# A change to a kernel

A Trainium2 kernel in raw Bass. Each change is traced through the code before it is run; then its result is given, and at the end why.

## The inputs

From the reference program:

~~~python
kernel_name = 'mk_sandwich_d2_jaxref_r8_45d5af'
~~~

The reference program's inputs, by name, type and shape:

~~~text
L0_attn_x: float32 [1, 2048, 256]
L0_attn_W_d_q: float32 [85, 256]
L0_attn_b_d_q: float32 [85]
L0_attn_q_norm_g: float32 [85]
L0_attn_q_norm_b: float32 [85]
L0_attn_W_u_q: float32 [256, 85]
L0_attn_b_u_q: float32 [256]
L0_attn_W_d_kv: float32 [136, 256]
L0_attn_b_d_kv: float32 [136]
L0_attn_kv_norm_g: float32 [128]
L0_attn_kv_norm_b: float32 [128]
L0_attn_W_u_kv: float32 [384, 128]
L0_attn_b_u_kv: float32 [384]
L0_attn_W_o: float32 [256, 256]
L0_attn_b_o: float32 [256]
L0_ffn_w_gate: int8 [256, 1024]
L0_ffn_w_up: int8 [256, 1024]
L0_ffn_w_down: int8 [1024, 256]
L0_ffn_s_gate: float32 [1024]
L0_ffn_s_up: float32 [1024]
L0_ffn_s_down: float32 [256]
L1_attn_w_qkv: float32 [768, 256]
L1_attn_b_qkv: float32 [768]
L1_attn_w_out: float32 [256, 256]
L1_attn_b_out: float32 [256]
L1_ffn_w_gate: int8 [256, 1024]
L1_ffn_w_up: int8 [256, 1024]
L1_ffn_w_down: int8 [1024, 256]
L1_ffn_s_gate: float32 [1024]
L1_ffn_s_up: float32 [1024]
L1_ffn_s_down: float32 [256]
~~~

## The kernel

This version passes the check below. Parts that the changes do not touch are left out, as marked.

~~~python
from contextlib import ExitStack
from collections import namedtuple
import numpy as np
import concourse.bass as bass
from concourse import mybir
ALU = mybir.AluOpType
ACT = mybir.ActivationFunctionType
AX = mybir.AxisListType
F32 = mybir.dt.float32
BF16 = mybir.dt.bfloat16
F16 = mybir.dt.float16
I8 = mybir.dt.int8
P = 128
T = 2048
C = 256
NT = T // P
KC = C // P
H = 16
DH = C // H
DQ = C // 3
DKV = C // 2
# ... lines 22 to 26 left out
CH = 512
NCH = T // CH
TPC = CH // P
HG = 4
NG = H // HG
Q_PARTS = (0, 0, 0, 1, 1, 2)
K_PARTS = (0, 1, 2, 0, 1, 0)
STACK_RUNS = ((0, 3), (3, 2), (5, 1))
HALF = 2
TH = T // HALF
CPH = NCH // HALF
NSTACK = DH * len(Q_PARTS)
NM = 3
KROWS = NSTACK + NM
VW = DH + 1
MASKED = -3.0e38
SCALE = 1.0 / DH ** 0.5
COLS = {"q_g": 0, "q_b": 1, "kv_g": 2, "kv_b": 3, "b_uq": 4, "b_uq_swap": 6, "b_kn": 8, "b_kr": 9,
        "b_qk1": 10, "s_gate": (14, 30), "s_up": (22, 38),
        "cos": 46, "sin": 48}
NCOLS = 50
ROWS = {"b_down": (0, DQ + DKV), "b_v": ((213, 256), (725, 256)), "b_o": ((469, 256), (981, 256)),
        "s_down": ((1237, 256), (1493, 256))}
NROWS = 1749
PB = 5
# ... lines 52 to 57 stand in the diff
def plan_attention():
    steps = STEP_ORDER
    n_steps = len(steps)
    s_units = [(n, h, r, c) for n, (_, Q) in enumerate(steps) for h in range(HG) for r in range(TPC)
               for c in range(Q + 1)]
    kts = [list(range(TPC * Q, TPC * Q + TPC)) + list(range(TPC * Q)) for _, Q in steps]
    t_list = [(n, i, kt, hp) for n in range(n_steps) for i, kt in enumerate(kts[n]) for hp in range(2)]
    pv_list = [(n, i, kt) for n in range(n_steps) for i, kt in enumerate(kts[n])]
    size = [sum(HG * (TPC * Q + r + 1) for r in range(TPC)) for _, Q in steps]
    upto = [sum(size[:n]) for n in range(n_steps + 1)] + [sum(size)]
    s_done = t_done = 0
    order = []
    pe = dve = act = pool = 0.0
    ring_free = [0.0] * RING
    m_parts, m_rows, evac, exp_end, t_end = {}, {}, {}, {}, {}
    pair_free = [0.0] * 2
    v_free = 0.0
# ... lines 75 to 81 stand in the diff
        if si < len(s_units) and s_units[si][0] < mt + 2:
            g = steps[s_units[si][0]][0]
            if g < 2 or g - 2 in t_end:
                n = t_list[ti][0] if ti < len(t_list) else n_steps - 1
                target = upto[n + 1] + (upto[n + 2] - upto[n + 1]) * (t_done - upto[n]) / size[n] + min(
                    LEAD, (upto[n_steps] - t_done) / LEAD_REST)
                cand.append((2 if s_done < target else 5, max(ring_free[ring % RING], t_end[g - 2] + LOAD_NS if g >= 2 else 0), "S"))
        if pi < len(pv_list) and pi in exp_end:
            n, i, kt = pv_list[pi]
            if i > 0 or n == 0 or n - 1 in evac:
# ... lines 92 to 98 stand in the diff
        pe = max(pe, ready)
        if kind == "S":
            n, h, r, c = s_units[si]
            g, Q = steps[n]
            width = CH if c < Q else P * (r + 1)
            pe += width / 2.4 + 6
            dve = max(dve, pe + PE_LAT) + width / 0.96 + DVE_NS
            ring_free[ring % RING] = dve + SEM_NS
            si += 1
            s_done += width // P
            last = si == len(s_units) or s_units[si][0] != n
            order.append(Step("S", n, g, Q, h=h, r=r, c=c, last=last, ring=ring))
            ring += 1
            if last:
                dve += 150
                pool = max(pool, dve + 100) + 900
                m_parts[n] = pool + 100
        elif kind == "MT":
            g, Q = steps[mt]
# ... lines 118 to 124 left out
        elif kind == "YT":
            g, Q = steps[yt]
# ... lines 127 to 132 left out
        elif kind == "T":
            n, i, kt, hp = t_list[ti]
            g, Q = steps[n]
            diag = kt >= TPC * Q
            off = P * (kt - TPC * Q) if diag else 0
# ... lines 138 to 141 left out
            last = i == len(kts[n]) - 1 and hp == 1
# ... lines 143 to 153 left out
        else:
            n, i, kt = pv_list[pi]
            g, Q = steps[n]
            diag = kt >= TPC * Q
            off = P * (kt - TPC * Q) if diag else 0
            sel_used += diag
            pe += 4 * (CH - off) / 2.4 * 1.08
            last = i == len(kts[n]) - 1
            order.append(Step("PV", n, g, Q, kt=kt, off=off, first=i == 0, last=last, j=pi,
                              sel=sel_used if diag else None))
# ... lines 164 to 168 left out
def build_program(nc, D, out):
    STEPS, ORDER = plan_attention()
    NSTEP = len(STEPS)
    RING_N = sum(1 for o in ORDER if o.ring is not None)
    T_N = sum(1 for o in ORDER if o.kind == "T")
    PV_N = sum(1 for o in ORDER if o.kind == "PV")
    SEL_N = max(o.sel for o in ORDER if o.kind == "PV" and o.sel is not None)
    MT_RING = {o.n: o.ring for o in ORDER if o.kind == "MT"}
    YT_RING = {o.n: o.ring for o in ORDER if o.kind == "YT"}
    LAST_T = {o.g: o.k for o in ORDER if o.kind == "T"}
    LAST_PV = {o.g: o.j for o in ORDER if o.kind == "PV"}
    with ExitStack() as ctx:
        def sb(name, shape, dt):
            return ctx.enter_context(nc.sbuf_tensor(name, shape, dt))
        def sem(name):
            return ctx.enter_context(nc.semaphore(name))
        X = sb("X", [P, NT, C], F32)
# ... lines 186 to 189 left out
        q_stack = sb("q_stack", [P, 2, HALF, HG, TH], BF16)
        k_stack = sb("k_stack", [P, 2, HALF, HG, TH], BF16)
# ... lines 192 to 196 left out
        ident = sb("ident", [P, P], F32)
        zeros = sb("zeros", [1, P], BF16)
        ident_bf = sb("ident_bf", [P, P], BF16)
        causal = sb("causal", [P, CH], F32)
        rem = sb("rem", [P, 2, CH], F32)
        parts = sb("parts", [P, PB, 3, CH], BF16)
        y_chunk = sb("y_chunk", [P, 2, CH], F32)
        m_tile = sb("m_tile", [P, 2, HG * TPC, NCH], F32)
        neg_max = sb("neg_max", [P, 2, HG * TPC], F32)
        m_rem = sb("m_rem", [P, 2, HG * TPC], F32)
        m_parts = sb("m_parts", [P, 2, P], BF16)
        m_rows = sb("m_rows", [NM * HG * TPC, 2, P], BF16)
        recip = sb("recip", [P, TPC, HG], F32)
# ... lines 210 to 214 left out
        ps = ctx.enter_context(nc.psum_tensor("ps", [P, 8, 512], F32))
        XT = region_a[:].rearrange("p (k t) -> p k t", k=KC)
        Y = region_a[:].rearrange("p (i c) -> p i c", i=NT)
        x16 = region_a[:].bitcast(F16).rearrange("p (s k t) -> p s k t", s=2, k=KC)
        V = region_v[:].rearrange("p (i c) -> p i c", i=NT)
        v_stage = region_vst[:].rearrange("p (b i h w) -> p b i h w", b=2, i=NT, h=HG)
        probs = region_p[:].rearrange("p (s h q) -> p s h q", s=SLOTS, h=HG)
# ... lines 222 to 244 left out
        psT = ps[:, 0:4, :].rearrange("p (b h) q -> p b h q", b=2)
        RING0, PV_BANK = 4, 7
# ... lines 247 to 267 left out
        SPLIT = ("u_ps", "hi", "rem", "mid", "lo", "v_ps", "v_sb")
        proj = [Sems("proj0", *SPLIT, "rot", "down_ps", "down_sb", "stat", "var", "std", "rstd", "z", "zt_ps", "zq_sb",
                     "zkv_sb"), Sems("proj1", *SPLIT)]
        parts_stored = [[sem(f"parts_stored{L}{b}") for b in range(PB)] for L in range(2)]
        stack_in = [[sem(f"stack{L}{b}") for b in range(2)] for L in range(2)]
        stack_half = [sem(f"stack_half{L}") for L in range(2)]
        s = Sems("att", "ring_filled", "ring_free", "negmax", "mparts", "t_filled", "exp_done", "selected",
                 "pv_done", "y_evac", "rcp", "v_staged", "v_ones")
        mrows_in = [sem(f"mrows_in{i}") for i in range(2)]
        MROWS_N = 16 * HG * (NSTEP // 2)
        oproj = [Sems(f"oproj{L}", "yt_ps", "yt_sb", "o_ps", "o_sb", "st") for L in range(2)]
        ffn = [Sems(f"ffn{L}", "gu_ps", "gate", "fuse", "rem", "lo", "down", "evac", "st") for L in range(2)]
        UNITS = [
            [(kind, 0, c) for c in range(NCH) for kind in ("kr", "q", "kn")] + [("q", 1, c) for c in range(NCH)],
            [("qk", m, c) for c in range(NCH) for m in (0, 2)] + [("qk", m, c) for c in range(NCH) for m in (1, 3)],
        ]
# ... lines 284 to 289 stand in the diff
            n = VU // (NU - EARLY[L])
            return range((u - EARLY[L]) * n, (u - EARLY[L] + 1) * n)
        def unit_dram(L, u):
            kind, m, c = UNITS[L][u]
            if kind == "qk":
                kind, m = ("q", m) if m < 2 else ("k", m - 2)
            half, ts = c // CPH, slice(c % CPH * CH, (c % CPH + 1) * CH)
            if kind in ("kn", "kr"):
                d = slice(0, DN) if kind == "kn" else slice(DN, DH)
                return D["k_parts0"][half, :, d, :, ts].rearrange("s d h t -> (d h) s t")
            return D["q_parts" if kind == "q" else "k_parts1"][m, half, :, :, :, ts].rearrange("s d h t -> (d h) s t")
        KPH = NT // HALF
# ... lines 302 to 307 left out
        def unit_bias(L, u):
            kind, m, c = UNITS[L][u]
            return {"kr": col("b_kr"), "q": col("b_uq", at=m), "kn": col("b_kn"), "qk": col("b_qk1", at=m)}[kind]
# ... lines 311 to 315 left out
        def q_at(o):
            return o.Q % CPH * CH
        block = ctx.enter_context(nc.Block())
        @block.sync
        def _(sp):
            xin = D["x"].rearrange("(i p) c -> p i c", p=P)
            for g in range(4):
                sp.dma_start(X[:, 4 * g:4 * g + 4, :], xin[:, 4 * g:4 * g + 4, :]).then_inc(x_in[g], 16)
            for L in range(2):
                def stack_dmas(g, halves=range(HALF)):
                    dmas = []
                    h0 = g % 2 * HG
                    for half in halves:
                        for first, n in STACK_RUNS:
                            rows_ = slice(first * DH, (first + n) * DH)
                            part = Q_PARTS[first]
                            src = D["q_parts"][g // 2, half, part:part + 1, :, h0:h0 + HG, :]
                            dmas.append((q_stack[rows_, g % 2, half, :, :].rearrange("p h t -> p (h t)"),
                                         src.rearrange("s d h t -> s d (h t)").broadcast_to([n, DH, HG * TH])))
                            src = (D["k_parts0"][half, 0:n, :, g * HG:(g + 1) * HG, :] if L == 0 else
# ... lines 336 to 357 left out
                for o in ORDER:
                    if o.kind == "MT":
                        sp.wait_ge(s.ring_free, L * RING_N + o.ring + 1)
                        for h in range(HG):
                            dst = q_stack[NSTACK:KROWS, o.g % 2, o.Q // CPH, h, q_at(o):q_at(o) + CH].rearrange(
                                "m (r t) -> m r t", r=TPC)
                            src = m_rows[h * NM * TPC:(h + 1) * NM * TPC, o.n % 2, :]
                            sp.dma_start(dst, src).then_inc(mrows_in[o.n % 2], 16)
                    if o.kind == "T" and o.k == LAST_T[o.g] and o.g + 2 < NG:
                        sp.wait_ge(s.t_filled, L * T_N + o.k + 1)
# ... lines 368 to 370 left out
            for g in range(4):
                sp.wait_ge(turn[4].added, 4 * g + 4)
                sp.dma_start(out.rearrange("(i p) c -> p i c", p=P)[:, 4 * g:4 * g + 4, :],
                             X[:, 4 * g:4 * g + 4, :]).then_inc(out_stored, 16)
            sp.wait_ge(out_stored, 64)
        @block.gpsimd
        def _(pool):
            def load_weights(L):
# ... lines 379 to 385 left out
                else:
                    pool.wait_ge(oproj[0].o_ps, NT // 2)
# ... lines 388 to 396 left out
            pool.dma_start(rows[:], D["rows"].broadcast_to([P, NROWS])).then_inc(rows_in, 16)
            pool.dma_start(rotary, D["rotary"].broadcast_to([P, 2 * C])).then_inc(rows_in, 16)
            load_weights(0)
            load_ffn(0)
            nc.gpsimd.memset(k_stack[NSTACK:KROWS, :, :, :, :], 1.0).then_inc(ones_done, 1)
            pool.wait_ge(ones_done, 1)
            def split_lo(L, u):
                pool.wait_ge(proj[L].mid, u + 1)
                nc.gpsimd.tensor_tensor(parts[:, u % PB, 2, :], rem[:, u % 2, :], parts[:, u % PB, 1, :],
                                        ALU.subtract).then_inc(proj[L].lo, 1)
            def add_residual(k, i):
                pool.wait_ge(turn[k].normed, i + 1)
                nc.gpsimd.tensor_tensor(X[:, i, :], X[:, i, :], A[:, i, :], ALU.add).then_inc(turn[k].added, 1)
            def stage_ones(L):
                nc.gpsimd.memset(v_stage[:, :, :, :, DH:VW], 1.0).then_inc(s.v_ones, 1)
            for L in range(2):
                if L == 0:
# ... lines 414 to 428 stand in the diff
                        mp = m_parts[:, o.n % 2, 0:NM * HG * TPC].rearrange("p (h s r) -> p s h r", s=NM, h=HG)
                        c0 = 4 * (L * NSTEP + o.n)
                        pool.wait_ge(s.negmax, L * NSTEP + o.n + 1)
                        if o.n >= 2:
                            pool.wait_ge(s.ring_filled, L * RING_N + MT_RING[o.n - 2] + 1)
                        nc.gpsimd.tensor_copy(mp[:, 0, :, :], nm).then_inc(s.mparts, 1)
                        pool.wait_ge(s.mparts, c0 + 1)
                        nc.gpsimd.tensor_tensor(mr, nm, mp[:, 0, :, :], ALU.subtract).then_inc(s.mparts, 1)
                        pool.wait_ge(s.mparts, c0 + 2)
# ... lines 438 to 443 stand in the diff
                        nc.gpsimd.affine_select(out=blk, in_=blk, compare_op=ALU.is_ge, fill=0.0, base=0,
                                                pattern=[[0, HG], [1, P]], channel_multiplier=-1
                                                ).then_inc(s.selected, 1)
                    if o.kind == "PV" and o.j == LAST_PV[o.g] and o.g + 2 < NG:
                        pool.wait_ge(s.pv_done, L * PV_N + o.j + 1)
                        stage_values(o.g + 2)
                for i in range(NT):
                    add_residual(1 + 2 * L, i)
                if L == 0:
                    load_weights(1)
                for u in range(NCH * NI):
                    c, i = divmod(u, NI)
                    pool.wait_ge(ffn[L].rem, u + 1)
# ... lines 457 to 468 left out
        def _(act):
# ... lines 470 to 477 left out
            def move_transposed(k, b):
                for u in range(2 * b, 2 * b + 2):
                    act.wait_ge(turn[k].tpose, u + 1)
                    src = ps[:, t_bank(k, u), :].rearrange("p (k t) -> p k t", k=KC)
                    if k % 2 == 0:
                        nc.scalar.copy(XT[:, :, u * 2 * P:(u + 1) * 2 * P], src).then_inc(turn[k].moved_a, 1)
                    else:
                        nc.scalar.copy(x16[:, 0, :, u * 2 * P:(u + 1) * 2 * P], src).then_inc(turn[k].moved_a, 1)
            def convert_ffn(L):
                act.wait_ge(wraw_in[L], 48)
                if L == 1:
                    act.wait_ge(ffn[0].down, NCH * NI)
                n = KC * INTER
                for k in range(3):
                    nc.scalar.copy(w_ffn[:, k * n:(k + 1) * n], w_raw[:, k * n:(k + 1) * n]).then_inc(wffn_done[L], 1)
            def split_hi(L, u):
# ... lines 494 to 500 stand in the diff
                nc.scalar.copy(parts[:, u % PB, 1, :], rem[:, u % 2, :]).then_inc(proj[L].mid, 1)
            act.dma_start(ident[:], D["ident"]).then_inc(ident_in, 16)
            act.dma_start(cols[:], D["cols"]).then_inc(consts_in, 16)
            act.dma_start(ident_bf[:], D["ident_bf"]).then_inc(consts_in, 16)
            act.dma_start(causal[:], D["causal"]).then_inc(consts_in, 16)
            act.wait_ge(setup_done, 4)
            act.wait_ge(consts_in, 48)
            for L in range(2):
                if L == 0:
                    for b in range(NCH):
# ... lines 511 to 513 left out
                else:
                    for b in range(NCH - 1):
                        move_transposed(2, b)
                    sqrt_residual(2, NCH - 1)
                move_transposed(2 * L, NCH - 1)
                def chunk_scalar(what, c):
# ... lines 520 to 524 left out
                    else:
                        act.wait_ge(p.zt_ps, c + 1)
                        nc.scalar.activation(cq_t[0:DQ, c * CH:(c + 1) * CH], ps[0:DQ, 6, :], ACT.Identity,
                                             scale=col("q_g", n=DQ), bias=col("q_b", n=DQ)).then_inc(p.zq_sb, 1)
# ... lines 529 to 536 left out
                for o in ORDER:
                    if o.kind == "T":
                        act.wait_ge(s.t_filled, L * T_N + o.k + 1)
                        if o.j >= SLOTS:
                            act.wait_ge(s.pv_done, L * PV_N + o.j - SLOTS + 1)
                        nc.scalar.activation(probs[:, o.j % SLOTS, 2 * o.hp:2 * o.hp + 2, o.off:CH],
                                             psT[:, o.k % 2, :, o.off:CH], ACT.Exp, scale=SCALE).then_inc(s.exp_done, 1)
                    if o.kind == "PV" and o.last:
                        act.wait_ge(s.pv_done, L * PV_N + o.j + 1)
# ... lines 546 to 588 left out
        def _(dve):
# ... lines 590 to 598 left out
            def normalize_branch(k, b):
# ... lines 600 to 602 left out
                nc.vector.reciprocal(rstd[:, bs, 0], std[:, bs, 0]).then_inc(tn.rstd_done, 1)
                dve.wait_ge(tn.rstd_done, b + 1)
                for i in range(TPC * b, TPC * (b + 1)):
                    nc.vector.tensor_scalar(A[:, i, :], A[:, i, :], mv[:, i, 0, 0:1], rstd[:, i, 0:1], ALU.subtract,
                                            ALU.mult).then_inc(tn.normed, 1)
            def stats_residual(k, b):
                if k == 0:
                    dve.wait_ge(x_in[b], 16)
                stats_of(X, b, 1, turn[k].var2, turn[k].stats2, turn[k].added if k > 0 else None)
            def normalize_residual(k, b):
# ... lines 613 to 615 left out
                nc.vector.reciprocal(rstd[:, bs, 1], std[:, bs, 1]).then_inc(tn.rstd2, 1)
                dve.wait_ge(tn.rstd2, b + 1)
                for i in range(TPC * b, TPC * (b + 1)):
                    nc.vector.tensor_scalar(A[:, i, :], X[:, i, :], mv[:, i, 1, 0:1], rstd[:, i, 1:2], ALU.subtract,
                                            ALU.mult).then_inc(tn.xhat, 1)
            def low_parts(k, b):
                for u in range(2 * b, 2 * b + 2):
                    dve.wait_ge(turn[k].moved_a, u + 1)
                    sl = slice(u * 2 * P, (u + 1) * 2 * P)
                    nc.vector.tensor_tensor(x16[:, 1, :, sl], ps[:, t_bank(k, u), :].rearrange("p (k t) -> p k t", k=KC),
                                            x16[:, 0, :, sl], ALU.subtract).then_inc(turn[k].moved_v, 1)
            def unit_rem(L, u):
                p = proj[L]
# ... lines 629 to 642 stand in the diff
            nc.vector.memset(ps[:, PV_BANK, :], 0.0).then_inc(setup_done, 1)
            for L in range(2):
                p = proj[L]
                if L == 0:
                    for b in range(NCH):
                        stats_residual(0, b)
                        if b > 0:
                            normalize_residual(0, b - 1)
                else:
                    normalize_residual(2, NCH - 2)
                    normalize_branch(2, NCH - 1)
                    stats_residual(2, NCH - 1)
                normalize_residual(2 * L, NCH - 1)
                if L == 0:
# ... lines 657 to 659 left out
                    for a, r in ((w_uq, rotary[0:DQ, 0:C]), (w_uq_swap, rotary[0:DQ, C:2 * C])):
                        nc.vector.tensor_tensor(a, a, r, ALU.mult).then_inc(p.rot, 1)
                    for a, name in (("b_uq", "cos"), ("b_uq_swap", "sin")):
                        nc.vector.tensor_tensor(col(a, 2), col(a, 2), col(name, 2), ALU.mult).then_inc(p.rot, 1)
                    dve.wait_ge(p.rot, 4)
                    nc.vector.tensor_tensor(w_uq, w_uq, w_uq_swap, ALU.add).then_inc(p.rot, 1)
# ... lines 666 to 668 left out
                    dve.wait_ge(turn[0].tpose, NT // 2)
                    halves = tuple(enumerate((slice(0, DQ), slice(DQ, DQ + DKV))))
                    def chunk_down(c):
                        first, end = TPC * c, TPC * (c + 1)
                        for i in range(first, end + 2):
                            if i < end:
                                dve.wait_ge(p.down_ps, i + 1)
                                nc.vector.tensor_tensor(c_down[:, i, :], ps[:, 4 + i % 2, 0:DQ + DKV], row("b_down"),
                                                        ALU.add).then_inc(p.down_sb, 1)
                            if first <= i - 1 < end:
                                dve.wait_ge(p.down_sb, i)
# ... lines 680 to 685 left out
                    def chunk_z(c):
                        bs = slice(TPC * c, TPC * (c + 1))
                        dve.wait_ge(p.std, c + 1)
                        nc.vector.reciprocal(rstd[:, bs, :], std[:, bs, :]).then_inc(p.rstd, 1)
                        dve.wait_ge(p.rstd, c + 1)
                        for i in range(TPC * c, TPC * (c + 1)):
                            for w, cs in halves:
                                nc.vector.tensor_scalar(c_down[:, i, cs], c_down[:, i, cs], mv[:, i, w, 0:1],
                                                        rstd[:, i, w:w + 1], ALU.subtract, ALU.mult).then_inc(p.z, 1)
                    def chunk_ckv(c):
                        dve.wait_ge(p.zt_ps, c + 1)
                        nc.vector.tensor_scalar(ckv_t[:, c * CH:(c + 1) * CH], ps[:, 7, :], col("kv_g"),
                                                col("kv_b"), ALU.mult, ALU.add).then_inc(p.zkv_sb, 1)
                    chunk = {"down": chunk_down, "z": chunk_z, "c": chunk_ckv}
                for u in range(NU):
# ... lines 701 to 745 stand in the diff
                    for i in range(TPC * b, TPC * (b + 1)):
                        if i % 2 == 0:
                            dve.wait_ge(q.o_ps, i // 2 + 1)
                        nc.vector.tensor_tensor(A[:, i, :], ps[:, 2 + i // 2 % 2, i % 2 * C:(i % 2 + 1) * C],
                                                row("b_o", L), ALU.add).then_inc(q.o_sb, 1)
                    stats_of(A, b, 0, q.st, turn[k1].stats_done, q.o_sb)
                o_value(0)
                o_value(1)
                normalize_branch(k1, 0)
# ... lines 755 to 763 left out
                def down_out(c):
                    dve.wait_ge(f.down, NI * (c + 1))
                    for t in range(TPC):
                        i = TPC * c + t
                        nc.vector.tensor_tensor(A[:, i, :], ps[:, 4 + t // 2, t % 2 * C:(t % 2 + 1) * C], row("s_down", L),
                                                ALU.mult).then_inc(f.evac, 1)
                    stats_of(A, c, 0, f.st, turn[2 + 2 * L].stats_done, f.evac)
                for u in range(NCH * NI):
# ... lines 772 to 775 left out
                    nc.vector.scalar_tensor_tensor(fuse_r[:, u % 3, :], ps[:, 2 + u % 2, :], col("s_up", layer=L, at=i),
                                                   gate_r[:, u % 2, :], ALU.mult, ALU.mult).then_inc(f.fuse, 1)
                    dve.wait_ge(f.fuse, u + 1)
                    nc.vector.tensor_tensor(frem_r[:, u % 3, :], fuse_r[:, u % 3, :], fuse_hi[:, u % 3, :],
                                            ALU.subtract).then_inc(f.rem, 1)
# ... lines 781 to 794 left out
                down_out(NCH - 1)
            normalize_branch(4, NCH - 1)
        @block.tensor
        def _(pe):
            def transpose_batch(k, b):
                for u in range(2 * b, 2 * b + 2):
                    if k % 2 == 1 and u >= 2:
                        pe.wait_ge(turn[k].moved_v, u - 1)
                    for t in range(2):
                        i = 2 * u + t
                        pe.wait_ge(turn[k].xhat, i + 1)
                        for kc in range(KC):
                            ins = pe.transpose(ps[:, t_bank(k, u), kc * 2 * P + t * P:kc * 2 * P + (t + 1) * P],
                                               A[:, i, kc * P:(kc + 1) * P], ident[:])
                    ins.then_inc(turn[k].tpose, 1)
            def mm(o, a, b, first, last):
                return pe.matmul(o, a, b, start=first, stop=last)
# ... lines 812 to 821 stand in the diff
                elif kind == "q":
                    pe.wait_ge(p.zq_sb, c + 1)
                    pe.wait_ge(p.rot, 6)
                    ins = mm(ps[:, b, :], w_uq[:, m * P:(m + 1) * P], cq_t[0:DQ, cs], True, True)
                elif kind == "kn":
                    pe.wait_ge(p.zkv_sb, c + 1)
                    ins = mm(ps[:, b, :], w_kn, ckv_t[:, cs], True, True)
                else:
# ... lines 830 to 835 stand in the diff
                    pe.wait_ge(p.zkv_sb, NCH)
                if v >= 2:
# ... lines 838 to 844 stand in the diff
                        ins = mm(o, ckv_t[:, ts], w_v0, True, True)
                    else:
                        for kc in range(KC):
                            ins = mm(o, XT[:, kc, ts], w_qkv[:, kc, 2 * C:3 * C], kc == 0, kc == KC - 1)
                ins.then_inc(p.v_ps, 1)
            pe.wait_ge(ident_in, 16)
            pe.wait_ge(setup_done, 4)
            for L in range(2):
                p = proj[L]
                for b in range(NCH - L):
                    transpose_batch(2 * L, b)
                pe.wait_ge(w_in[L], 16 * (7 if L == 0 else 2))
                if L == 0:
                    pe.wait_ge(turn[0].moved_a, NT // 2)
                def chunk_tensor(what, c):
                    p = proj[0]
                    for i in range(TPC * c, TPC * (c + 1)):
                        if what == "down":
                            if i >= 2:
                                pe.wait_ge(p.down_sb, i - 1)
                            for kc in range(KC):
                                ins = mm(ps[:, 4 + i % 2, 0:DQ + DKV], XT[:, kc, i * P:(i + 1) * P], w_down[:, kc, :],
                                         kc == 0, kc == KC - 1)
                            ins.then_inc(p.down_ps, 1)
                        else:
                            if i == TPC * c and c > 0:
                                pe.wait_ge(p.zq_sb, c)
                                pe.wait_ge(p.zkv_sb, c)
                            t = i - TPC * c
                            pe.wait_ge(p.z, 2 * i + 2)
                            pe.transpose(ps[0:DQ, 6, t * P:(t + 1) * P], c_down[:, i, 0:DQ], ident[:])
                            ins = pe.transpose(ps[:, 7, t * P:(t + 1) * P], c_down[:, i, DQ:DQ + DKV], ident[:])
                    if what == "zt":
                        ins.then_inc(p.zt_ps, 1)
                for u in range(NU):
                    for what, c in before(L, PE_BEFORE, u):
                        chunk_tensor(what, c)
                    if L == 1 and u in (0, 2, 4):
                        pe.wait_ge(turn[2].moved_a, 4 if u == 0 else 2 * (u // 2 + 1))
                        if u == 4:
                            pe.wait_ge(f.evac, NT)
# ... lines 886 to 891 stand in the diff
                    pe.wait_ge(consts_in, 48)
# ... lines 893 to 951 stand in the diff
                def o_transpose(u):
                    if u >= 2:
                        pe.wait_ge(q.yt_sb, u - 1)
                    for t in range(2):
                        for kc in range(KC):
                            ins = pe.transpose(ps[:, u % 2, (2 * t + kc) * P:(2 * t + kc + 1) * P],
                                               Y[:, 2 * u + t, kc * P:(kc + 1) * P], ident[:])
                    ins.then_inc(q.yt_ps, 1)
                o_transpose(0)
                for u in range(NT // 2):
                    if u + 1 < NT // 2:
# ... lines 963 to 966 left out
                    for t in range(2):
                        for kc in range(KC):
                            ins = mm(ps[:, 2 + u % 2, t * C:(t + 1) * C], y_t[:, u % 2, 2 * t + kc, :], w_o[:, kc, :],
                                     kc == 0, kc == KC - 1)
                    ins.then_inc(q.o_ps, 1)
# ... lines 972 to 975 left out
                def down(u):
# ... lines 977 to 983 left out
                    for t in range(TPC):
                        for k, part in enumerate((fuse_hi, frem_hi, flo_r)):
                            ins = mm(ps[:, 4 + t // 2, t % 2 * C:(t % 2 + 1) * C], part[:, u % 3, t * P:(t + 1) * P],
                                     w_dn[:, i, :], False, i == NI - 1 and k == 2 and t % 2 == 1)
                    ins.then_inc(f.down, 1)
                for u in range(NCH * NI):
# ... lines 990 to 994 left out
                    for w, bank in ((w_gate, u % 2), (w_up, 2 + u % 2)):
                        for kc in range(KC):
                            for k in range(2):
                                ins = mm(ps[:, bank, :], w[:, kc, i * P:(i + 1) * P],
# ... lines 999 to 1008 left out
def kernel(**inputs):
# ... lines 1010 to 1035 left out
    for L in range(2):
# ... lines 1037 to 1059 left out
    D = {k: nc.dram_tensor(f"in_{k}", v.shape, mybir.dt.from_np(v.dtype), kind="ExternalInput").ap()
         for k, v in arrays.items()}
    for name, shape in (("q_parts", (2, HALF, 3, DH, H // 2, TH)), ("k_parts0", (HALF, 3, DH, H, TH)),
                        ("k_parts1", (2, HALF, 3, DH, H // 2, TH))):
        D[name] = nc.dram_tensor(name, shape, BF16, kind="Internal").ap()
# ... lines 1065 to 1068 left out
~~~

## The check

Each version is built for the chip and then run in the instruction-level simulator with its race detector on. The run must end, and the outputs must be finite and agree with the reference within bounds. A version can fail by a data race, a semaphore race, a deadlock, NaN or inf, wrong values, a read of memory that it has not written, or a refusal by the build. The simulator fills memory that was never written with NaN and refuses most reads of bytes that still belong to an earlier tile.

## Change 1, to the kernel above

~~~diff
--- before.py
+++ after.py
@@ -52,6 +52,7 @@
 RING = 3
 SLOTS = 3
 PE_LAT, SEM_NS, DVE_NS, LOAD_NS = 160, 80, 70, 20000
+EARLY_S = 32
 STEP_ORDER = [(g, Q) for g in range(NG) for Q in (range(NCH) if g % 2 == 0 else reversed(range(NCH)))]
 LEAD, LEAD_REST = 280, 3
 Step = namedtuple("Step", "kind n g Q h r c kt off first last hp ring k j sel", defaults=(None,) * 14)
@@ -75,7 +76,7 @@
     ring = k = si = mt = yt = ti = pi = sel = sel_used = 0
     while yt < n_steps:
         cand = []
-        if mt < n_steps and mt in m_parts:
+        if mt < n_steps and mt in m_parts and si >= EARLY_S:
             cand.append((0, max(m_parts[mt], ring_free[ring % RING]), "MT"))
         if yt in evac:
             cand.append((1, max(evac[yt], ring_free[ring % RING]), "YT"))
@@ -92,7 +93,7 @@
                 cand.append((4.5, max(exp_end[pi], v_free if i == 0 else 0), "PV"))
         if ti < len(t_list):
             n, i, kt, hp = t_list[ti]
-            if n in m_rows and ti // 2 < pi + SLOTS:
+            if n in m_rows and ti // 2 < pi + SLOTS and si >= EARLY_S:
                 cand.append((4, max(m_rows[n], pair_free[k % 2]), "T"))
         ready_now = [x for x in cand if x[1] <= pe + 1]
         _, ready, kind = min(ready_now) if ready_now else min(cand, key=lambda x: (x[1], x[0]))
@@ -284,6 +285,9 @@
         NU = 16
         VU = NT // 2
         EARLY = (12, 8)
+        def scores_after(L, u):
+            n = EARLY_S // (NU - EARLY[L])
+            return ORDER[(u - EARLY[L]) * n:(u - EARLY[L] + 1) * n] if u >= EARLY[L] else []
         def v_after(L, u):
             if u < EARLY[L]:
                 return range(0)
@@ -414,15 +418,10 @@
                     stage_ones(0)
                 for u in range(NU):
                     split_lo(L, u)
-                pool.wait_ge(proj[L].v_sb, VU)
-                if L == 1:
-                    stage_ones(1)
                 def stage_values(g):
                     nc.gpsimd.tensor_copy(v_stage[:, g % 2, :, :, 0:DH],
                                           V[:, :, g * HG * DH:(g + 1) * HG * DH].rearrange("p i (h d) -> p i h d", h=HG)
                                           ).then_inc(s.v_staged, 1)
-                stage_values(0)
-                stage_values(1)
                 for o in ORDER:
                     if o.kind == "S" and o.last:
                         nm, mr = (m[:, o.n % 2, :].rearrange("p (h r) -> p h r", h=HG) for m in (neg_max, m_rem))
@@ -438,6 +437,12 @@
                         nc.gpsimd.tensor_copy(mp[:, 1, :, :], mr).then_inc(s.mparts, 1)
                         pool.wait_ge(s.mparts, c0 + 3)
                         nc.gpsimd.tensor_tensor(mp[:, 2, :, :], mr, mp[:, 1, :, :], ALU.subtract).then_inc(s.mparts, 1)
+                        if o.n == 0:
+                            pool.wait_ge(proj[L].v_sb, VU)
+                            if L == 1:
+                                stage_ones(1)
+                            stage_values(0)
+                            stage_values(1)
                     if o.kind == "T" and o.first and o.hp == 1:
                         pool.wait_ge(s.exp_done, L * T_N + o.k + 1)
                         blk = probs[:, o.j % SLOTS, :, o.off:o.off + P]
@@ -494,7 +499,7 @@
                 act.wait_ge(proj[L].u_ps, u + 1)
                 if u >= PB:
                     act.wait_ge(parts_stored[L][u % PB], 16 * (u // PB))
-                nc.scalar.activation(parts[:, u % PB, 0, :], ps[:, u % 4, :], ACT.Identity,
+                nc.scalar.activation(parts[:, u % PB, 0, :], ps[:, u % 3, :], ACT.Identity,
                                      bias=unit_bias(L, u)).then_inc(proj[L].hi, 1)
             def split_mid(L, u):
                 act.wait_ge(proj[L].rem, u + 1)
@@ -629,14 +634,52 @@
                 dve.wait_ge(p.hi, u + 1)
                 if u >= 2:
                     dve.wait_ge(p.lo, u - 1)
-                nc.vector.scalar_tensor_tensor(rem[:, u % 2, :], ps[:, u % 4, :], unit_bias(L, u), parts[:, u % PB, 0, :],
+                nc.vector.scalar_tensor_tensor(rem[:, u % 2, :], ps[:, u % 3, :], unit_bias(L, u), parts[:, u % PB, 0, :],
                                                ALU.add, ALU.subtract).then_inc(p.rem, 1)
             def v_value(L, v):
                 dve.wait_ge(proj[L].v_ps, v + 1)
                 for t in range(2):
-                    ins = nc.vector.tensor_tensor(V[:, 2 * v + t, :], ps[:, 6 + v % 2, t * C:(t + 1) * C],
+                    ins = nc.vector.tensor_tensor(V[:, 2 * v + t, :], ps[:, (3, 7)[v % 2], t * C:(t + 1) * C],
                                                   row("b_v", L), ALU.add)
                 ins.then_inc(proj[L].v_sb, 1)
+            def attend(L, orders):
+                base = L * RING_N
+                for o in orders:
+                    if o.kind == "S":
+                        n = CH if o.c < o.Q else P * (o.r + 1)
+                        if o.h == o.r == o.c == 0 and o.n >= 2:
+                            dve.wait_ge(s.negmax, L * NSTEP + o.n - 1)
+                        dve.wait_ge(s.ring_filled, base + o.ring + 1)
+                        scores = ps[:, RING0 + o.ring % RING, 0:n]
+                        maximum = m_tile[:, o.n % 2, o.h * TPC + o.r, o.c:o.c + 1]
+                        if o.c < o.Q:
+                            nc.vector.tensor_reduce(maximum, scores, AX.X, ALU.max).then_inc(s.ring_free, 1)
+                        else:
+                            nc.vector.tensor_tensor_reduce(scores, scores, causal[:, CH - n:CH], 1.0, MASKED, ALU.add,
+                                                           ALU.max, maximum).then_inc(s.ring_free, 1)
+                        if o.last:
+                            dve.wait_ge(s.ring_free, base + o.ring + 1)
+                            if o.n >= 2:
+                                dve.wait_ge(s.mparts, 4 * (L * NSTEP + o.n - 1))
+                            nc.vector.tensor_reduce(neg_max[:, o.n % 2, :], m_tile[:, o.n % 2, :, 0:o.Q + 1], AX.X,
+                                                    ALU.max, negate=True).then_inc(s.negmax, 1)
+                    if o.kind == "MT":
+                        dve.wait_ge(s.ring_filled, base + o.ring + 1)
+                        if o.n >= 2:
+                            dve.wait_ge(mrows_in[o.n % 2], L * MROWS_N + 16 * HG * (o.n // 2))
+                        src = ps[0:NM * HG * TPC, RING0 + o.ring % RING, 0:P // 2].bitcast(BF16)
+                        nc.vector.tensor_copy(m_rows[:, o.n % 2, :], src).then_inc(s.ring_free, 1)
+                    if o.kind == "YT":
+                        dve.wait_ge(s.ring_filled, base + o.ring + 1)
+                        y4 = ps[:, RING0 + o.ring % RING, :].rearrange("p (r h w) -> p r h w", r=TPC, h=HG)
+                        if o.n >= 1:
+                            dve.wait_ge(s.ring_free, base + YT_RING[o.n - 1] + 1)
+                        nc.vector.reciprocal(recip[:], y4[:, :, :, DH]).then_inc(s.rcp, 1)
+                        dve.wait_ge(s.rcp, L * NSTEP + o.n + 1)
+                        dst = Y[:, TPC * o.Q:TPC * (o.Q + 1), o.g * HG * DH:(o.g + 1) * HG * DH]
+                        nc.vector.tensor_tensor(dst.rearrange("p r (h d) -> p r h d", h=HG), y4[:, :, :, 0:DH],
+                                                recip[:].rearrange("p r (h o) -> p r h o", o=1)
+                                                .broadcast_to([P, TPC, HG, DH]), ALU.mult).then_inc(s.ring_free, 1)
             nc.vector.memset(m_parts[:], 0.0).then_inc(setup_done, 1)
             nc.vector.memset(eps[:], EPS).then_inc(setup_done, 1)
             nc.vector.memset(zeros[:], 0.0).then_inc(setup_done, 1)
@@ -701,45 +744,10 @@
                     for what, c in before(L, DVE_BEFORE, u):
                         chunk[what](c)
                     unit_rem(L, u)
+                    attend(L, scores_after(L, u))
                     for v in v_after(L, u):
                         v_value(L, v)
-                base = L * RING_N
-                for o in ORDER:
-                    if o.kind == "S":
-                        n = CH if o.c < o.Q else P * (o.r + 1)
-                        if o.h == o.r == o.c == 0 and o.n >= 2:
-                            dve.wait_ge(s.negmax, L * NSTEP + o.n - 1)
-                        dve.wait_ge(s.ring_filled, base + o.ring + 1)
-                        scores = ps[:, RING0 + o.ring % RING, 0:n]
-                        maximum = m_tile[:, o.n % 2, o.h * TPC + o.r, o.c:o.c + 1]
-                        if o.c < o.Q:
-                            nc.vector.tensor_reduce(maximum, scores, AX.X, ALU.max).then_inc(s.ring_free, 1)
-                        else:
-                            nc.vector.tensor_tensor_reduce(scores, scores, causal[:, CH - n:CH], 1.0, MASKED, ALU.add,
-                                                           ALU.max, maximum).then_inc(s.ring_free, 1)
-                        if o.last:
-                            dve.wait_ge(s.ring_free, base + o.ring + 1)
-                            if o.n >= 2:
-                                dve.wait_ge(s.mparts, 4 * (L * NSTEP + o.n - 1))
-                            nc.vector.tensor_reduce(neg_max[:, o.n % 2, :], m_tile[:, o.n % 2, :, 0:o.Q + 1], AX.X,
-                                                    ALU.max, negate=True).then_inc(s.negmax, 1)
-                    if o.kind == "MT":
-                        dve.wait_ge(s.ring_filled, base + o.ring + 1)
-                        if o.n >= 2:
-                            dve.wait_ge(mrows_in[o.n % 2], L * MROWS_N + 16 * HG * (o.n // 2))
-                        src = ps[0:NM * HG * TPC, RING0 + o.ring % RING, 0:P // 2].bitcast(BF16)
-                        nc.vector.tensor_copy(m_rows[:, o.n % 2, :], src).then_inc(s.ring_free, 1)
-                    if o.kind == "YT":
-                        dve.wait_ge(s.ring_filled, base + o.ring + 1)
-                        y4 = ps[:, RING0 + o.ring % RING, :].rearrange("p (r h w) -> p r h w", r=TPC, h=HG)
-                        if o.n >= 1:
-                            dve.wait_ge(s.ring_free, base + YT_RING[o.n - 1] + 1)
-                        nc.vector.reciprocal(recip[:], y4[:, :, :, DH]).then_inc(s.rcp, 1)
-                        dve.wait_ge(s.rcp, L * NSTEP + o.n + 1)
-                        dst = Y[:, TPC * o.Q:TPC * (o.Q + 1), o.g * HG * DH:(o.g + 1) * HG * DH]
-                        nc.vector.tensor_tensor(dst.rearrange("p r (h d) -> p r h d", h=HG), y4[:, :, :, 0:DH],
-                                                recip[:].rearrange("p r (h o) -> p r h o", o=1)
-                                                .broadcast_to([P, TPC, HG, DH]), ALU.mult).then_inc(s.ring_free, 1)
+                attend(L, ORDER[EARLY_S:])
                 q = oproj[L]
                 k1, k2 = 1 + 2 * L, 2 + 2 * L
                 def o_value(b):
@@ -812,10 +820,10 @@
             def unit_products(L, u):
                 p = proj[L]
                 kind, m, c = UNITS[L][u]
-                b = u % 4
+                b = u % 3
                 cs = slice(c * CH, (c + 1) * CH)
-                if u >= 4:
-                    pe.wait_ge(p.rem, u - 3)
+                if u >= 3:
+                    pe.wait_ge(p.rem, u - 2)
                 if kind == "kr":
                     for kc in range(KC):
                         ins = mm(ps[:, b, :], w_kr[:, kc, :], XT[:, kc, cs], kc == 0, kc == KC - 1)
@@ -830,6 +838,59 @@
                     for kc in range(KC):
                         ins = mm(ps[:, b, :], w_qkv[:, kc, m * P:(m + 1) * P], XT[:, kc, cs], kc == 0, kc == KC - 1)
                 ins.then_inc(p.u_ps, 1)
+            seen = set()
+            stepped = set()
+            n_half = 16 * 2 * len(STACK_RUNS)
+            def attend(L, orders):
+                for o in orders:
+                    if o.ring is not None and o.ring >= RING:
+                        pe.wait_ge(s.ring_free, L * RING_N + o.ring - RING + 1)
+                    if o.kind == "S":
+                        if (L, o.g) not in seen and (o.g > 0 or o.Q >= NCH // 2):
+                            seen.add((L, o.g))
+                            pe.wait_ge(stack_in[L][o.g % 2], n_half * (HALF * (o.g // 2 + 1) - (o.g % 2 == 0)))
+                        n = CH if o.c < o.Q else P * (o.r + 1)
+                        bank = ps[:, RING0 + o.ring % RING, :]
+                        ins = mm(bank[:, 0:n], q_stack[0:NSTACK, o.g % 2, o.Q // CPH, o.h, q_at(o) + o.r * P:q_at(o) + (o.r + 1) * P],
+                                 k_stack[0:NSTACK, o.g % 2, o.c // CPH, o.h, o.c % CPH * CH:o.c % CPH * CH + n], True, True)
+                        ins.then_inc(s.ring_filled, 1)
+                    if o.kind == "MT":
+                        pe.wait_ge(s.mparts, 4 * (L * NSTEP + o.n + 1))
+                        pe.transpose(ps[:, RING0 + o.ring % RING, 0:P // 2].bitcast(BF16),
+                                     m_parts[:, o.n % 2, :], ident_bf[:]).then_inc(s.ring_filled, 1)
+                    if o.kind == "T":
+                        if (L, o.n) not in stepped:
+                            stepped.add((L, o.n))
+                            pe.wait_ge(mrows_in[o.n % 2], L * MROWS_N + 16 * HG * (o.n // 2 + 1))
+                        if o.k >= 2:
+                            pe.wait_ge(s.exp_done, L * T_N + o.k - 1)
+                        for h in range(2):
+                            hh = 2 * o.hp + h
+                            ins = mm(psT[:, o.k % 2, h, o.off:CH],
+                                     k_stack[0:KROWS, o.g % 2, o.kt // KPH, hh, o.kt % KPH * P:(o.kt % KPH + 1) * P],
+                                     q_stack[0:KROWS, o.g % 2, o.Q // CPH, hh, q_at(o) + o.off:q_at(o) + CH], True, True)
+                        ins.then_inc(s.t_filled, 1)
+                    if o.kind == "PV":
+                        if o.sel is not None:
+                            pe.wait_ge(s.selected, L * SEL_N + o.sel)
+                        else:
+                            pe.wait_ge(s.exp_done, L * T_N + 2 * o.j + 2)
+                        if o.first:
+                            pe.wait_ge(s.v_staged, L * NG + o.g + 1)
+                            if o.n == 0:
+                                pe.wait_ge(s.v_ones, L + 1)
+                            if o.n > 0:
+                                pe.wait_ge(s.y_evac, L * NSTEP + o.n)
+                        for h in range(HG):
+                            ins = mm(ps[32 * h:32 * h + VW, PV_BANK, o.off:CH], v_stage[:, o.g % 2, o.kt, h, :],
+                                     probs[:, o.j % SLOTS, h, o.off:CH], o.first, o.last)
+                        ins.then_inc(s.pv_done, 1)
+                    if o.kind == "YT":
+                        pe.wait_ge(s.y_evac, L * NSTEP + o.n + 1)
+                        for r in range(TPC):
+                            ins = pe.transpose(ps[:, RING0 + o.ring % RING, r * P:(r + 1) * P],
+                                               y_chunk[:, o.n % 2, r * P:(r + 1) * P], ident[:])
+                        ins.then_inc(s.ring_filled, 1)
             def v_products(L, v):
                 p = proj[L]
                 if L == 0 and v == 0:
@@ -838,7 +899,7 @@
                     pe.wait_ge(p.v_sb, v - 1)
                 for t in range(2):
                     ts = slice((2 * v + t) * P, (2 * v + t + 1) * P)
-                    o = ps[:, 6 + v % 2, t * C:(t + 1) * C]
+                    o = ps[:, (3, 7)[v % 2], t * C:(t + 1) * C]
                     if L == 0:
                         if v < 2:
                             pe.wait_ge(p.zq_sb, NCH)
@@ -886,6 +947,12 @@
                             transpose_batch(2, NCH - 1)
                             pe.wait_ge(turn[2].moved_a, NT // 2)
                     unit_products(L, u)
+                    if u == EARLY[L]:
+                        if L == 0:
+                            pe.wait_ge(p.down_sb, NT)
+                            pe.wait_ge(p.zq_sb, NCH)
+                        pe.wait_ge(stack_half[L], n_half)
+                    attend(L, scores_after(L, u))
                     for v in v_after(L, u):
                         v_products(L, v)
                 if L == 0:
@@ -893,59 +960,7 @@
                     pe.wait_ge(ones_done, 1)
                 pe.wait_ge(p.rem, NU)
                 pe.wait_ge(p.v_sb, VU)
-                seen = set()
-                n_half = 16 * 2 * len(STACK_RUNS)
-                pe.wait_ge(stack_half[L], n_half)
-                stepped = set()
-                for o in ORDER:
-                    if o.ring is not None and o.ring >= RING:
-                        pe.wait_ge(s.ring_free, L * RING_N + o.ring - RING + 1)
-                    if o.kind == "S":
-                        if o.g not in seen and (o.g > 0 or o.Q >= NCH // 2):
-                            seen.add(o.g)
-                            pe.wait_ge(stack_in[L][o.g % 2], n_half * (HALF * (o.g // 2 + 1) - (o.g % 2 == 0)))
-                        n = CH if o.c < o.Q else P * (o.r + 1)
-                        bank = ps[:, RING0 + o.ring % RING, :]
-                        ins = mm(bank[:, 0:n], q_stack[0:NSTACK, o.g % 2, o.Q // CPH, o.h, q_at(o) + o.r * P:q_at(o) + (o.r + 1) * P],
-                                 k_stack[0:NSTACK, o.g % 2, o.c // CPH, o.h, o.c % CPH * CH:o.c % CPH * CH + n], True, True)
-                        ins.then_inc(s.ring_filled, 1)
-                    if o.kind == "MT":
-                        pe.wait_ge(s.mparts, 4 * (L * NSTEP + o.n + 1))
-                        pe.transpose(ps[:, RING0 + o.ring % RING, 0:P // 2].bitcast(BF16),
-                                     m_parts[:, o.n % 2, :], ident_bf[:]).then_inc(s.ring_filled, 1)
-                    if o.kind == "T":
-                        if o.n not in stepped:
-                            stepped.add(o.n)
-                            pe.wait_ge(mrows_in[o.n % 2], L * MROWS_N + 16 * HG * (o.n // 2 + 1))
-                        if o.k >= 2:
-                            pe.wait_ge(s.exp_done, L * T_N + o.k - 1)
-                        for h in range(2):
-                            hh = 2 * o.hp + h
-                            ins = mm(psT[:, o.k % 2, h, o.off:CH],
-                                     k_stack[0:KROWS, o.g % 2, o.kt // KPH, hh, o.kt % KPH * P:(o.kt % KPH + 1) * P],
-                                     q_stack[0:KROWS, o.g % 2, o.Q // CPH, hh, q_at(o) + o.off:q_at(o) + CH], True, True)
-                        ins.then_inc(s.t_filled, 1)
-                    if o.kind == "PV":
-                        if o.sel is not None:
-                            pe.wait_ge(s.selected, L * SEL_N + o.sel)
-                        else:
-                            pe.wait_ge(s.exp_done, L * T_N + 2 * o.j + 2)
-                        if o.first:
-                            pe.wait_ge(s.v_staged, L * NG + o.g + 1)
-                            if o.n == 0:
-                                pe.wait_ge(s.v_ones, L + 1)
-                            if o.n > 0:
-                                pe.wait_ge(s.y_evac, L * NSTEP + o.n)
-                        for h in range(HG):
-                            ins = mm(ps[32 * h:32 * h + VW, PV_BANK, o.off:CH], v_stage[:, o.g % 2, o.kt, h, :],
-                                     probs[:, o.j % SLOTS, h, o.off:CH], o.first, o.last)
-                        ins.then_inc(s.pv_done, 1)
-                    if o.kind == "YT":
-                        pe.wait_ge(s.y_evac, L * NSTEP + o.n + 1)
-                        for r in range(TPC):
-                            ins = pe.transpose(ps[:, RING0 + o.ring % RING, r * P:(r + 1) * P],
-                                               y_chunk[:, o.n % 2, r * P:(r + 1) * P], ident[:])
-                        ins.then_inc(s.ring_filled, 1)
+                attend(L, ORDER[EARLY_S:])
                 pe.wait_ge(s.ring_free, (L + 1) * RING_N)
                 pe.wait_ge(s.exp_done, (L + 1) * T_N)
                 q = oproj[L]
~~~

### Trace

1. The hunks in order.
   - `EARLY_S = 32` is added. `plan_attention` holds MT and T back until `si >= EARLY_S`.
   - `scores_after(L, u)` slices `ORDER`.
   - Pool moves `wait_ge(v_sb, VU)`, `stage_ones(1)` and two `stage_values` behind the step-0 `mparts` work.
   - ACT and DVE read units from bank `u % 3` instead of `u % 4`. V moves from banks 6, 7 to 3, 7.
   - DVE and PE attention loops become `attend(L, orders)`, called per unit and then with `ORDER[EARLY_S:]`.
   - PE waits `rem` at `u - 2` from `u >= 3`. At `u == EARLY[L]` it waits `stack_half`, and in L=0 also `down_sb` and `zq_sb`. `seen` and `stepped` are keyed by `(L, ...)`.

2. Are the first 32 entries of `ORDER` all S? MT and T are barred while si < 32. PV needs `exp_end`, hence a T; YT needs `evac`, hence a PV. S needs `s_units[si][0] < mt + 2`, so steps 0 and 1 are open with mt = 0. Step 0 (g 0, Q 0) has 4·4·1 = 16 units and step 1 (Q 1) has 4·4·2 = 32. That is 48, so `cand` is never empty and ring numbers 0 to 31 are S.

3. Do the slices cover them once? L=0: n = 32 // 4 = 8, so u=12 gives 0..7, u=13 gives 8..15, and u=15 gives 24..31. L=1: n = 32 // 8 = 4, so u=8 gives 0..3 and u=15 gives 28..31. The remaining call starts at 32. PE and DVE use the same slices, so neither skips nor repeats an entry.

4. Unit banks. Units 0, 1, 2 use banks 0, 1, 2 with no wait; unit 3 reuses bank 0 after `rem >= 1`, which is unit 0. Unit 8 waits 6 for unit 5, and unit 15 waits 13 for unit 12. `unit_rem` itself waits `hi`, so the ACT read also lies before `rem`. Both readers use `u % 3`, so writer and readers agree.

5. V banks. v=0 uses bank 3, v=1 bank 7, and v=2 bank 3 after `v_sb >= 1`. No unit uses bank 3 now. In L=0 its possible earlier user is the transposes, covered by `wait_ge(turn[0].moved_a, NT // 2)`. Bank 7 held `zt`, whose DVE reader increments `zkv_sb`; the `kn` unit 11 already waited for 4. In L=1 bank 3 held an FFN up product; PE waits `f.evac, NT` at u=4, and DVE's evacuations follow the fuse reads they depend on through `down`. That comes before v=0 at u=8.

6. Do early scores in banks 4 to 6 collide with projection work? In L=0 banks 4 and 5 hold `down` and bank 6 `zt`. PE waits `down_sb, NT` (DVE's reads) and `zq_sb, NCH` (ACT's read of bank 6) before score 0. Could either wait stall on a chunk not yet issued? Unit 11 needs zkv for chunk 3, so all chunks have already been issued. In L=1 banks 4 and 5 were FFN accumulators and some banks held transposes; `f.evac, NT` and `moved_a, NT // 2` both precede u=8. `t_bank` is left out, but all its ACT readers for k=2 are counted by that latter wait.

7. Ring handshake. Scores 0, 1, 2 take banks 4, 5, 6; score 3 waits `ring_free >= 1`, score 8 waits 6, and score 31 waits 29. DVE increments `ring_free` in the same order. For L=1 the first three need no wait because PE passed `ring_free >= (L + 1) * RING_N` at L=0's end.

8. Can PE and DVE lock each other at u=12? PE issues unit 12, scores 0..7, then v 0 and 1. DVE does rem 12, scores 0..7, then v 0 and 1. Rem 12 needs `hi` 13 (unit 12, already issued) and `lo >= 11`, which needs `mid` 11 and so `rem` 11, both earlier. Score 3 needs only DVE's first score. The order is the same on both queues, so no cycle appears between them.

9. Data for scores. Early S has g=0 and Q 0 or 1, so q half 0; c <= 1 means k half 0. PE waits `stack_half[L] >= n_half` = 16·2·3 = 96: three runs, two DMAs each, which matches full completion, as the Trainium skill's DMA page requires. In L=0 half 0 comes from units 0 to 5 and in L=1 from units 0 to 3. PE has issued units 0..12 or 0..8 before blocking. Where SP issues the half-0 loads is in omitted lines; no shown line makes it depend on unit 13 or 9. `ones_done` is not needed, since S reads rows 0:96 and the memset writes from 96.

10. Half 1. `seen` is untouched by early entries because o.Q < 2, and the first Q=2 entry of g=0 waits `stack_in` 96·(2·1 − 1) = 96. With `(L, o.g)` the layer-1 waits are taken again. `stepped` likewise repeats the `mrows_in` waits per layer.

11. DVE operands early: `causal` comes from a consts DMA. ACT waits `consts_in, 48` before any `hi`, and DVE waits `hi` before rem 12, so the load is ordered. `m_tile` step 0 is complete at entry 15, where DVE waits its own `ring_free` 16 before the `neg_max` reduction. That closes the same-engine read after write.

12. Pool. It finishes 16 `split_lo`, then the step-0 entry waits `negmax`, writes four `mparts` increments, then waits `v_sb` = 8. Could `v_sb` need Pool? DVE's early attend waits on `mparts` only for o.n >= 2, so v 0..7 finish without it. `stage_values(0)` and `(1)` precede any Pool select, and the first PV waits `v_staged`, whose counts stay L·4 + g + 1. `stage_ones(1)` still precedes layer 1's first PV through `v_ones`.

13. After unit 15, PE waits `p.rem, NU` and `p.v_sb, VU` before entry 32. T writes banks 0 to 3 and PV writes bank 7, so both follow the last reads of units and V. YT writes Y, which aliases XT; it lies beyond all XT matmuls in PE order and DVE waits `ring_filled` for it.

14. The modified plan still issues S of step n only when MT of n − 2 is already emitted, so Pool's `MT_RING[o.n - 2]` wait refers backwards. The common linear order is kept on every queue.

15. Weighing. The riskiest new access is score 0 to 2 into banks 4 to 6 while projections run, closed by `down_sb, NT` and `zq_sb, NCH` in L=0 and by `f.evac` with `moved_a` in L=1. The residual risk is a hang if hidden SP lines place half-0 loads behind a later unit. Nothing printed shows it. The forecast is a pass.

Verdict before the run: it passes the check (chance of passing: 82 in 100).

### Result

The version deadlocked.

~~~text
DeadlockException: Deadlock detected!
simulate(): machine quiescent with 38 timeline(s) still parked — deadlock:
  core 0 I-12724: parked on SemWait { wait: SyncWait { sync_type: semaphore, id: 188, ant_name: Some("proj1_rem"), wait_mode: sem_ge_imm, wait_value: Some(1), wait_reg: None }, receive_overhead_ns: 29 }
  core 0 I-235: parked on SemWait { wait: SyncWait { sync_type: semaphore, id: 190, ant_name: Some("proj1_lo"), wait_mode: sem_ge_imm, wait_value: Some(1), wait_reg: None }, receive_overhead_ns: 0 }
  core 0 I-2682: parked on SemWait { wait: SyncWait { sync_type: semaphore, id: 147, ant_name: Some("turn2_tpose"), wait_mode: sem_ge_imm, wait_value: Some(7), wait_reg: None }, receive_overhead_ns: 8 }
[cut]
~~~

## Trying a fix

Layer 1 stops in a cycle. `proj1_rem` at 1 is PE's wait before unit 3, `p.rem, u - 2`. `turn2_tpose` at 7 is ACT's wait in `move_transposed(2, NCH - 1)`, for u=6, which ACT runs before any layer-1 `split_hi`. PE issues those transposes only at `u == 4`, behind unit 3. So rem 1 needs `hi` 1, which needs ACT past the transposes, which need PE past unit 3. With four banks the first rem wait came at unit 4, after the transposes; `b = u % 3` and `if u >= 3` moved it ahead of them. `proj1_lo` at 1 only follows, its waiter likely SP; the list is cut. A repair can issue the last batch before unit 3 with every wait it had, including `moved_a` at 6. Restoring four banks would take bank 3 from V.

~~~diff
--- before.py
+++ after.py
@@ -941,7 +941,7 @@
                     for what, c in before(L, PE_BEFORE, u):
                         chunk_tensor(what, c)
-                    if L == 1 and u in (0, 2, 4):
-                        pe.wait_ge(turn[2].moved_a, 4 if u == 0 else 2 * (u // 2 + 1))
-                        if u == 4:
+                    if L == 1 and u in (0, 2, 3):
+                        pe.wait_ge(turn[2].moved_a, 4 if u < 3 else 6)
+                        if u == 3:
                             pe.wait_ge(f.evac, NT)
                             transpose_batch(2, NCH - 1)
~~~

PE now waits `moved_a` 6 and `f.evac`, transposes the last batch and waits `moved_a` 8 before unit 3. None of these needs a layer-1 unit result, so ACT reaches `split_hi` and rem 1 arrives. The old order kept the batch clear of unread units in banks 0 to 3, so the move should not collide. Unit 4's XT chunk is covered by 8. The risk left is a hidden fault in the early layer-1 scores or the left-out SP loads. Chance of passing: 82 in 100.

The patched version passed the check.

The pass confirms that the cycle is gone and that the early layer-1 scores brought no second fault in the simulator; the patched version was not run on a chip. The patch cures the fault: the same waits and transposes now stand ahead of unit 3. It gives up unit 3's place before the `f.evac` wait. That the last batch keeps clear of banks 0 to 3 was inferred, since `t_bank` is left out; the run raised no race there.

## Why change 1 failed

The rule is from the code: a queue that stops at a wait cannot issue what stands behind it, so nothing that the wait's signal depends on may stand there. Before the change, units 0 to 3 had a bank each and needed no `rem`; the first such wait, at unit 4, stood behind the last transposes. These waits would hang a chip as well (not run).

The trace in hindsight. Step 4 counted `pe.wait_ge(p.rem, u - 2)` correctly as bank protection, but took it that `rem` for unit 0 would arrive. It never set unit 3 beside the layer-1 block at u = 4. Step 8 looked for a cycle only at u = 12, where layer 0's early scores begin.

Step 6 used `f.evac` and the final `moved_a` wait as orderings before u = 8 without asking whether PE reaches u = 4. Step 9's claim that PE has issued units 0..8 before blocking is false in layer 1: it issues 0 to 2 and stops.

The printed lines `range(NCH - L)`, ACT's `move_transposed(2 * L, NCH - 1)` and PE's `transpose_batch(2, NCH - 1)` under `if u == 4:`, set beside the new `if u >= 3:`, were enough to find it. The hang that step 15 left open, SP loads behind a later unit, is another one, and the patched version ended its run without it. The bank counts in steps 4, 5 and 7 hold.

To carry over. When a change adds a wait or brings one forward, as a cut in a rotation of banks does, find the first trip that now waits, in each layer, and check that nothing its signal depends on is issued later on the waiting engine's own queue.
